# A change to a kernel

A Trainium2 kernel in Tile. Each change is traced through the code before it is run; then its result is given, and at the end why.

## The kernel

This version passes the check below. Parts that the changes do not touch are left out, as marked.

~~~python
import math
from contextlib import ExitStack
import numpy as np
import concourse.bass as bass
import concourse.tile as tile
from concourse import mybir
from concourse._compat import with_exitstack
from concourse.masks import make_identity
F32 = mybir.dt.float32
F32R = mybir.dt.float32r
I32 = mybir.dt.int32
U32 = mybir.dt.uint32
# ... lines 13 to 15 left out
PSUM = bass.MemoryType.PSUM
DRAM = bass.MemoryType.DRAM
P = 128
S = 2048
D = 128
NT = S // P
CW = 512
NC = S // CW
TC = CW // P
E = 8
NH = 16
HD = 8
NG = 4
NEG = -1.0e30
# ... lines 30 to 37 stand in the diff
def tile_macaron(ctx: ExitStack, tc: tile.TileContext, a: dict, out: bass.AP):
    nc = tc.nc
    const = ctx.enter_context(tc.tile_pool(name="const", bufs=1))
    act = None
    small = ctx.enter_context(tc.tile_pool(name="small", bufs=2))
    dram = ctx.enter_context(tc.tile_pool(name="dram", bufs=1, space=DRAM))
    loads = [nc.sync, nc.scalar, nc.gpsimd]
    turn = {"load": 0, "evac": 0, "q": 0}
# ... lines 46 to 52 stand in the diff
        if turn["evac"] % 2:
            nc.scalar.copy(dst, src)
        else:
            nc.vector.tensor_copy(dst, src)
        turn["evac"] += 1
    order = {"pinned": False}
    def pin(ins):
        if order["pinned"]:
            tc.keep_in_program_order(ins)
    def mm(dst, lhsT, rhs, start=True, stop=True):
        pin(nc.tensor.matmul(dst, lhsT=lhsT, rhs=rhs, start=start, stop=stop))
    def transpose(dst, src):
        pin(nc.tensor.transpose(dst, src, ident))
    ident = const.tile([P, P], F32, name="ident")
    make_identity(nc, ident)
    anti = const.tile([P, P], F32, name="anti")
# ... lines 69 to 73 left out
    mask_qk = const.tile([P, P], F32, name="mask_qk")
# ... lines 75 to 79 left out
    mask_kq = const.tile([P, P], F32, name="mask_kq")
# ... lines 81 to 85 left out
    ones = const.tile([P, P], F32, name="ones")
    nc.gpsimd.memset(ones, 1.0)
    iota_i = const.tile([P, E], I32, name="iota_i")
    nc.gpsimd.iota(iota_i, pattern=[[1, E]], base=0, channel_multiplier=0)
    iota = const.tile([P, E], F32, name="iota")
    nc.vector.tensor_copy(iota, iota_i)
    iota8 = const.tile([P, E], F32, name="iota8")
    nc.vector.tensor_scalar_add(iota8, iota, float(E))
    before = const.tile([P, P], F32, name="before")
    nc.gpsimd.memset(before, 0.0)
    nc.gpsimd.affine_select(
        out=before, in_=before, compare_op=ALU.is_ge, fill=1.0, base=0,
        pattern=[[-1, P]], channel_multiplier=1,
    )
    iota_xi = const.tile([P, XT], I32, name="iota_xi")
    nc.gpsimd.iota(iota_xi, pattern=[[1, XT]], base=0, channel_multiplier=0)
    iota_x = const.tile([P, XT], F32, name="iota_x")
    nc.vector.tensor_copy(iota_x, iota_xi)
    pidx_i = const.tile([P, 1], I32, name="pidx_i")
    nc.gpsimd.iota(pidx_i, pattern=[[0, 1]], base=0, channel_multiplier=1)
    pidx = const.tile([P, 1], F32, name="pidx")
    nc.vector.tensor_copy(pidx, pidx_i)
# ... lines 108 to 113 stand in the diff
            out=x[:, c * TC : (c + 1) * TC, :],
            in_=a["x"][c * CW : (c + 1) * CW, :].rearrange("(t p) d -> p t d", p=P),
        )
    def inv_sqrt(pool, var, shape, tag):
        v = pool.tile(shape, F32, tag=tag + "_v", name=tag + "_v")
        nc.vector.tensor_scalar_add(v, var, 1e-5)
        g = pool.tile(shape, I32, tag=tag + "_g", name=tag + "_g")
        nc.vector.tensor_single_scalar(g, v.bitcast(I32), 1, op=ALU.logical_shift_right)
        nc.vector.tensor_scalar(g, g, -1.0, float(0x5F3759DF), ALU.mult, ALU.add)
        r = pool.tile(shape, F32, tag=tag + "_r", name=tag + "_r")
        prev = g.bitcast(F32)
        for _ in range(3):
            h = pool.tile(shape, F32, tag=tag + "_h", name=tag + "_h")
# ... lines 127 to 131 left out
    def layernorm_chunk(src, dst, c):
        stats = small.tile([P, TC, 6], F32, tag="ln_stats", name="ln_stats")
        mv = small.tile([P, TC, 2], F32, tag="ln_mv", name="ln_mv")
        for t in range(TC):
            nc.vector.bn_stats(stats[:, t, :], src[:, c * TC + t, :])
            nc.vector.bn_aggr(mv[:, t, :], stats[:, t, :])
        rstd = inv_sqrt(small, mv[:, :, 1], [P, TC], "ln")
        for t in range(TC):
            nc.vector.tensor_scalar(
                dst[:, c * TC + t, :], src[:, c * TC + t, :],
                mv[:, t, 0:1], rstd[:, t : t + 1], ALU.subtract, ALU.mult,
            )
    def layernorm(src, dst):
        for c in range(NC):
            layernorm_chunk(src, dst, c)
    def transposed(psum, src, dst):
        for c in range(NC):
            ps = psum.tile([P, CW], F32, tag="tp", name="tp")
            for t in range(TC):
                nc.tensor.transpose(ps[:, t * P : (t + 1) * P], src[:, c * TC + t, :], ident)
            evac(dst[:, c * CW : (c + 1) * CW], ps)
    def normed(psum, want_natural=False):
        xn = act.tile([P, NT, D], F32, tag="xn", name="xn")
        layernorm(x, xn)
        xnT = act.tile([P, S], F32, tag="xnT", name="xnT")
        transposed(psum, xn, xnT)
        return xn, xnT
    def bias_rows(dst, row, n):
        mm(dst, ones[0:1, :], row.unsqueeze(1).to_broadcast([1, n, row.shape[1]]), stop=False)
    def add_to_x(c, ps, scale):
        xs = x[:, c * TC : (c + 1) * TC, :]
        nc.vector.scalar_tensor_tensor(xs, ps, scale, xs, ALU.mult, ALU.add)
    def project_to_x(psum, lhsT, weight, row, scale):
        for c in range(NC):
# ... lines 166 to 168 left out
            for t in range(TC):
                i = c * TC + t
                mm(ps[:, t, :], lhsT[:, i * P : (i + 1) * P], weight,
                   start=row is None, stop=row is None or t == TC - 1)
            add_to_x(c, ps, scale)
    def top2(pool, logits):
        NT = logits.shape[1]
        def t3(n):
            return pool.tile([P, NT, E], F32, tag="r_" + n, name="r_" + n)
        def t2(n):
            return pool.tile([P, NT], F32, tag="r_" + n, name="r_" + n)
        def wide(v):
            return v.unsqueeze(2).to_broadcast([P, NT, E])
        idx = iota.unsqueeze(1).to_broadcast([P, NT, E])
        idx8 = iota8.unsqueeze(1).to_broadcast([P, NT, E])
# ... lines 184 to 192 left out
        rest = t3("rest")
        nc.vector.scalar_tensor_tensor(rest, oh1, NEG, logits, ALU.mult, ALU.add)
        m2, i2, oh2 = first_max(rest, "2")
# ... lines 196 to 203 left out
    def l0_ffn(w):
        with tc.tile_pool(name="l0f_ps", bufs=2, space=PSUM) as psum:
            _, xnT = normed(psum)
            project_to_x(psum, xnT, w["weff"], w["l0_b"], 0.5)
    def l0_weights(pool):
        w = {n: load(pool, n) for n in ("l0_WT", "l0_VT", "l0_CT", "l0_b", "qk", "ov")}
        with tc.tile_pool(name="l0w_ps", bufs=1, space=PSUM) as psum:
            ps = psum.tile([P, D], F32, name="weff_ps")
            mm(ps, w["l0_VT"], w["l0_CT"])
# ... lines 213 to 215 left out
    def l0_attn(w):
        scale = 1.0 / math.sqrt(D)
        half = S // 2
        with ExitStack() as es:
            sb1 = es.enter_context(tc.tile_pool(name="l0a1", bufs=1))
            sb = es.enter_context(tc.tile_pool(name="l0a", bufs=2))
            zT = sb1.tile([P, S], F32, name="zT")
            v = sb1.tile([P, NT, D], F32, name="v")
            with tc.tile_pool(name="l0a_pre", bufs=2, space=PSUM) as psum:
                _, xnT = normed(psum)
                for c in range(NC):
                    ps = psum.tile([P, CW], F32, tag="tp", name="z_ps")
                    mm(ps, w["qk"], xnT[:, c * CW : (c + 1) * CW])
                    evac(zT[:, c * CW : (c + 1) * CW], ps)
                    pv = psum.tile([P, TC, D], F32, tag="pv", name="v_ps")
                    for t in range(TC):
                        i = c * TC + t
                        mm(pv[:, t, :], xnT[:, i * P : (i + 1) * P], w["ov"])
                    evac(v[:, c * TC : (c + 1) * TC, :], pv)
            ps_s = es.enter_context(tc.tile_pool(name="l0a_s", bufs=3, space=PSUM))
            ps_1 = es.enter_context(tc.tile_pool(name="l0a_1", bufs=1, space=PSUM))
            for i in range(NT):
                n = (i + 1) * P
                nh = (n + half - 1) // half
                pr = sb.tile([P, S], F32, tag="pr", name="pr")
# ... lines 241 to 243 left out
                for h in range(nh):
                    wd = min(half, n - h * half)
                    sc = ps_s.tile([P, half], F32, tag="sc", name="sc")
                    for k0 in range(0, wd, CW):
                        kw = min(CW, wd - k0)
                        mm(sc[:, k0 : k0 + kw], zT[:, i * P : (i + 1) * P],
                           xnT[:, h * half + k0 : h * half + k0 + kw])
# ... lines 251 to 255 left out
                    parts.append((sc, wd))
# ... lines 257 to 259 left out
                for h, (sc, wd) in enumerate(parts):
                    nc.scalar.activation(
                        pr[:, h * half : h * half + wd], sc[:, :wd], AF.Exp,
                        bias=nb, scale=scale, accum_out=den[:, h : h + 1],
                    )
                rd = small.tile([P, 1], F32, tag="a_rd", name="a_rd")
                nc.vector.tensor_reduce(rd, den[:, :nh], AX.X, ALU.add)
                nc.vector.reciprocal(rd, rd)
                prT = sb.tile([P, S], F32, tag="prT", name="prT")
                for k0 in range(0, i + 1, TC):
                    kn = min(TC, i + 1 - k0)
                    pt = ps_1.tile([P, CW], F32, tag="pt", name="pt")
                    for t in range(kn):
                        nc.tensor.transpose(
                            pt[:, t * P : (t + 1) * P], pr[:, (k0 + t) * P : (k0 + t + 1) * P], ident
                        )
                    evac(prT[:, k0 * P : (k0 + kn) * P], pt[:, : kn * P])
                po = ps_1.tile([P, D], F32, tag="po", name="po")
# ... lines 278 to 294 stand in the diff
            mm(pn[:, 0, :], blk, absa)
            mm(pn[:, 1, :], ones, absa)
            total = sb.tile([P, 1], F32, name="total")
            nc.vector.tensor_reduce(total, pn[:, 1, :], AX.X, ALU.add)
            big = sb.tile([P, 1], F32, name="big")
            nc.vector.tensor_scalar(big, total, 1.0 / NK, 1e-4, ALU.mult, ALU.is_gt)
            not_big = sb.tile([P, 1], F32, name="not_big")
            nc.vector.tensor_scalar(not_big, big, -1.0, 1.0, ALU.mult, ALU.add)
            an = sb.tile([P, NP], F32, name="an")
# ... lines 304 to 397 stand in the diff
            sb1 = es.enter_context(tc.tile_pool(name="m1", bufs=1))
            sb = es.enter_context(tc.tile_pool(name="m", bufs=3))
            psum = es.enter_context(tc.tile_pool(name="m_ps", bufs=2, space=PSUM))
            _, xnT = normed(psum)
            pl = psum.tile([P, NT, E], F32, tag="tp", name="pl")
            for i in range(NT):
                mm(pl[:, i, :], xnT[:, i * P : (i + 1) * P], w["l1_gT"])
            logits = sb1.tile([P, NT, E], F32, name="logits")
            nc.vector.tensor_copy(logits, pl)
            (p1, _, oh1), (p2, _, oh2) = top2(sb1, logits)
            gate = sb1.tile([P, NT, E], F32, name="gate")
            g2 = sb1.tile([P, NT, E], F32, name="g2")
            nc.vector.tensor_tensor(gate, oh1, p1.unsqueeze(2).to_broadcast([P, NT, E]), ALU.mult)
            nc.vector.tensor_tensor(g2, oh2, p2.unsqueeze(2).to_broadcast([P, NT, E]), ALU.mult)
            nc.vector.tensor_tensor(gate, gate, g2, ALU.add)
            nc.vector.tensor_scalar_mul(gate, gate, 0.5)
            for c in range(NC):
                xc = xnT[:, c * CW : (c + 1) * CW]
                for e in range(E):
                    hid = sb.tile([P, HB, CW], F32, tag="hid", name="hid")
                    for hb in range(HB):
                        p_1 = psum.tile([P, CW], F32, tag="h1", name="h1")
                        p_2 = psum.tile([P, CW], F32, tag="h2", name="h2")
                        mm(p_1, w["l1_w12T"][:, e, hb * P : (hb + 1) * P], xc)
                        mm(p_2, w["l1_w12T"][:, e, (HB + hb) * P : (HB + hb + 1) * P], xc)
# ... lines 423 to 425 left out
                    for t in range(TC):
                        for hb in range(HB):
                            mm(po[:, t, :], hid[:, hb, t * P : (t + 1) * P], w["l1_w3T"][:, e, hb, :],
# ... lines 429 to 434 left out
    def l2_weights(pool):
        w = {}
        with tc.tile_pool(name="l2i", bufs=1) as tmp:
            for n in ("l2_wgT", "l2_wuT", "l2_wdT"):
                wi = load(tmp, n, dtype=I32)
                w[n] = pool.tile(list(wi.shape), F32, tag=n, name=n)
                nc.vector.tensor_copy(w[n], wi)
                nc.vector.tensor_scalar_mul(w[n], w[n], float(np.float32(1.0 / 127.0)))
        return w
    def l2_ffn(w):
        HB = 3
        with ExitStack() as es:
            sb = es.enter_context(tc.tile_pool(name="f2", bufs=2))
            psum = es.enter_context(tc.tile_pool(name="f2_ps", bufs=2, space=PSUM))
            _, xnT = normed(psum)
            for c in range(NC):
                xc = xnT[:, c * CW : (c + 1) * CW]
                hid = sb.tile([P, HB, CW], F32, tag="hid", name="hid")
                for hb in range(HB):
                    pg = psum.tile([P, CW], F32, tag="pg", name="pg")
                    pu = psum.tile([P, CW], F32, tag="pu", name="pu")
                    mm(pg, w["l2_wgT"][:, hb * P : (hb + 1) * P], xc)
                    mm(pu, w["l2_wuT"][:, hb * P : (hb + 1) * P], xc)
# ... lines 458 to 460 left out
                for t in range(TC):
                    for hb in range(HB):
                        mm(po[:, t, :], hid[:, hb, t * P : (t + 1) * P], w["l2_wdT"][:, hb, :],
# ... lines 464 to 469 left out
    def heads_attention(es, psum, project, v_of, causal, exp_scale, finish):
        NPAIR = NH // 2
        KR = 4 * HD
        HV = HD + 1
        pp = es.enter_context(tc.tile_pool(name="pp", bufs=11))
        sp = es.enter_context(tc.tile_pool(name="hsp", bufs=2))
        ps_s = es.enter_context(tc.tile_pool(name="hs", bufs=2, space=PSUM))
        ps_o = es.enter_context(tc.tile_pool(name="ho", bufs=1, space=PSUM))
        va = va_flat[:, :, 0 : NH * HV].rearrange("p t (h r) -> p t h r", r=HV)
        def send(which, c):
# ... lines 480 to 482 left out
            d = (dq if which == "q" else dk)[c]
            for n, src in enumerate(parts):
                nc.sync.dma_start(out=d[:, n * HD : (n + 1) * HD, :], in_=src.bitcast(F32))
        def rows_of(d, j):
            return d.rearrange("(p j) r w -> j r p w", j=2)[j]
        for c in range(NC):
            send("k", c)
            for j in range(2):
                for n in range(2):
                    r = j * KD + n * 2 * HD
                    nc.sync.dma_start(
                        out=kp[r : r + 2 * HD, :, c * CW : (c + 1) * CW].bitcast(F32), in_=rows_of(dk[c], j)
# ... lines 495 to 498 left out
            evac(va[:, c * TC : (c + 1) * TC, :, 0:HD], pv.rearrange("p t (h d) -> p t h d", d=HD))
        units = [(qc, g) for qc in range(NC) for g in range(NG)]
        queries = {}
        def begin(u):
            qc, g = u
            qp = qps[turn["q"] % len(qps)]
            turn["q"] += 1
            for j in range(2):
                nc.sync.dma_start(
                    out=qp[j * KD : j * KD + KR + 2, :, :].bitcast(F32),
                    in_=rows_of(dq[qc], j)[:, 2 * g : 2 * g + 2, :],
                )
            mx = small.tile([P, TC, 4, NC], F32, tag="h_mx", name="h_mx")
            queries[u] = qp, mx
        def score(u, t, kc, p):
# ... lines 514 to 518 left out
            for j in range(2):
                r = slice(j * KD, (j + 1) * KD)
                mm(sc[:, j, :wd], qp[r, p, t * P : (t + 1) * P],
                   kp[r, 2 * g + p, kc * CW : kc * CW + wd])
            if diag:
                nc.vector.tensor_tensor(
                    sc[:, :, wd - P : wd], sc[:, :, wd - P : wd],
                    mask_qk.unsqueeze(1).to_broadcast([P, 2, P]), ALU.add,
                )
            nc.vector.tensor_reduce(mx[:, t, 2 * p : 2 * p + 2, kc], sc[:, :, :wd], AX.X, ALU.max)
        def maxima(u):
            qc, g = u
            qp, mx = queries[u]
            nk = qc + 1 if causal else NC
# ... lines 533 to 546 left out
            nc.scalar.copy(mT, pt)
            for s in range(4):
                r = (s % 2) * KD + KR
# ... lines 550 to 554 left out
        def weight(u, kb, p):
# ... lines 556 to 560 left out
            for j in range(2):
                sc = psum.tile([P, CW], F32, tag="tp", name="st")
                r = slice(j * KD, (j + 1) * KD)
                mm(sc[:, off:], kp[r, 2 * g + p, kb * P : (kb + 1) * P], qp[r, p, off:])
                tiles.append(sc)
            for sc in tiles:
# ... lines 567 to 572 left out
                weighted.setdefault((u, kb), []).append(pr)
        def accumulate(u, kb):
            qc, g = u
            nkb = (qc + 1) * TC if causal else NT
# ... lines 577 to 580 left out
            for s, pr in enumerate(weighted.pop((u, kb))):
                v0 = (4 * g + s) * HV
                mm(av[s * 32 : (s + 1) * 32, off:], va_flat[:, kb, v0 : v0 + 32],
# ... lines 584 to 586 left out
        def close(u):
# ... lines 588 to 591 left out
            nc.scalar.copy(ot, outs.pop(u))
# ... lines 593 to 598 left out
            nc.vector.reciprocal(rd, pt4[:, :, :, HD])
            nc.vector.tensor_tensor(
                contexts[qc][:, :, g * 32 : (g + 1) * 32].rearrange("p t (s d) -> p t s d", d=HD),
                pt4[:, :, :, 0:HD], rd.unsqueeze(3).to_broadcast([P, TC, 4, HD]), ALU.mult,
            )
            if g == NG - 1:
# ... lines 605 to 610 left out
                nc.scalar.copy(ctxT, ps)
# ... lines 612 to 614 left out
        for c in range(1, NC):
            send("q", c)
        scores, weights = [], []
        for u in units:
            nk = u[0] + 1 if causal else NC
            nkb = (u[0] + 1) * TC if causal else NT
# ... lines 621 to 628 left out
        last = None
        def run(tasks):
            for _, task in tasks:
                after = next(task, None)
                if after is not None:
                    waiting.append((n + after, task))
        order["pinned"] = True
        n = ns = nw = 0
        while nw < len(weights) or last or waiting:
# ... lines 638 to 656 left out
            if last and accumulate(*last):
                run([(n, close(last[0]))])
            run(due)
            last = w
# ... lines 661 to 667 left out
    def rope_attention(pre, wp, causal):
        with ExitStack() as es:
            sb1 = es.enter_context(tc.tile_pool(name=pre + "1", bufs=1))
            sb = es.enter_context(tc.tile_pool(name=pre + "2", bufs=2))
            psum = es.enter_context(tc.tile_pool(name=pre + "_ps", bufs=3, space=PSUM))
            _, xnT = normed(psum)
            cols = wp[pre + "_bcol"]
# ... lines 675 to 706 left out
            def finish(c, ctxT):
# ... lines 708 to 710 left out
                for t in range(TC):
                    mm(ps[:, t, :], ctxT[:, t * P : (t + 1) * P], wp[pre + "_o"],
                       start=False, stop=t == TC - 1)
                add_to_x(c, ps, 1.0)
            heads_attention(es, psum, project, v_of, causal, 1.0 / math.sqrt(HD), finish)
    def rope_weights(pool, pre):
        names = ("qA", "qB", "kA", "kB", "bcol", "v", "bv", "o", "bo")
        return {f"{pre}_{n}": load(pool, f"{pre}_{n}") for n in names}
    def l3_block(w):
        with ExitStack() as blk:
            keep = blk.enter_context(tc.tile_pool(name="b3", bufs=1))
            y = keep.tile([P, NT, D], F32, name="y")
            with ExitStack() as es:
                sb1 = es.enter_context(tc.tile_pool(name="b3a", bufs=1))
                sb = es.enter_context(tc.tile_pool(name="b3b", bufs=2))
                psum = es.enter_context(tc.tile_pool(name="b3_ps", bufs=3, space=PSUM))
                src, srcT = normed(psum)
                def project(which, c, hi, lo):
                    ps = psum.tile([P, CW], F32, tag="tp", name=which + "_ps")
                    mm(ps, w["b3_" + which], srcT[:, c * CW : (c + 1) * CW])
                    full = sb.tile([P, CW], F32, tag="full", name="full")
                    nc.vector.tensor_copy(full, ps)
                    if which == "q":
                        ps = psum.tile([P, CW], F32, tag="tp", name="t_ps")
                        mm(ps, w["b3_sw"], full)
# ... lines 736 to 738 left out
                    nc.scalar.copy(hi, full)
                    nc.gpsimd.tensor_tensor(lo, full, hi.bitcast(F32), ALU.subtract)
                def v_of(c):
                    ps = psum.tile([P, TC, D], F32, tag="tp", name="v_ps")
                    for t in range(TC):
                        i = c * TC + t
                        mm(ps[:, t, :], srcT[:, i * P : (i + 1) * P], w["b3_v"])
                    return ps
                def finish(c, ctxT):
                    ps = psum.tile([P, CW], F32, tag="tp", name="g_ps")
                    mm(ps, w["b3_g"], ctxT)
# ... lines 750 to 755 left out
                    for t in range(TC):
                        mm(ps[:, t, :], sg[:, t * P : (t + 1) * P], w["b3_o"])
                    ts_ = slice(c * TC, (c + 1) * TC)
                    nc.vector.tensor_tensor(y[:, ts_, :], src[:, ts_, :], ps, ALU.add)
                heads_attention(es, psum, project, v_of, False, 1.0 / math.sqrt(HD), finish)
            routed_experts(w, y)
    def routed_experts(w, y):
        with ExitStack() as es:
            sb1 = es.enter_context(tc.tile_pool(name="b3c", bufs=1))
            sb = es.enter_context(tc.tile_pool(name="b3d", bufs=2))
            fetch = es.enter_context(tc.tile_pool(name="b3f", bufs=6))
            psum = es.enter_context(tc.tile_pool(name="b3e_ps", bufs=4, space=PSUM))
            ps_h = es.enter_context(tc.tile_pool(name="b3h_ps", bufs=3, space=PSUM))
            ps_o = es.enter_context(tc.tile_pool(name="b3o_ps", bufs=1, space=PSUM))
            F = 256
            FB = F // P
            def bc(row, n):
                return row.unsqueeze(1).to_broadcast([P, n, row.shape[1]])
            def col(v, n=E):
                return v.unsqueeze(2).to_broadcast([P, v.shape[1], n])
            xx = act.tile([P, NT, D], F32, tag="xn", name="xx")
            rank = sb1.tile([P, NT], F32, name="rank")
            chosen = sb1.tile([P, NT], F32, name="chosen")
            oh = sb1.tile([P, NT, E], F32, name="oh")
            rw = sb1.tile([P, NT], F32, name="rw")
            count = sb1.tile([P, NT + 1, E], F32, name="count")
            nc.vector.memset(count[:, 0, :], 0.0)
            sel_1 = sb1.tile([2 * E, E + XT], F32, name="sel_1")
            nc.vector.tensor_scalar(sel_1[:, :E], iota[0 : 2 * E, :], pidx8[0 : 2 * E, :], None, ALU.is_equal)
            for c in range(NC):
                ts_ = slice(c * TC, (c + 1) * TC)
                xc = xx[:, ts_, :]
                layernorm_chunk(y, xx, c)
# ... lines 789 to 794 left out
                nc.scalar.copy(xT, ps)
                pl = ps_o.tile([P, TC, E], F32, tag="po", name="pl")
                for t in range(TC):
                    mm(pl[:, t, :], xT[:, t * P : (t + 1) * P], w["b3_mg"])
# ... lines 799 to 806 left out
                mm(pr[:, 0, :, :], before, oh[:, ts_, :])
                mm(pr[:, 1, :, :], ones, oh[:, ts_, :])
# ... lines 809 to 815 left out
                row = sb.tile([P, TC], F32, tag="row", name="row")
                nc.vector.scalar_tensor_tensor(row, chosen[:, ts_], float(S), rank[:, ts_], ALU.mult, ALU.add)
                row_i = sb.tile([P, TC], U32, tag="row_i", name="row_i")
                nc.vector.tensor_copy(row_i, row)
                for t in range(TC):
                    nc.gpsimd.indirect_dma_start(
                        xg[:, :], bass.IndirectOffsetOnAxis(ap=row_i[:, t : t + 1], axis=0),
# ... lines 823 to 830 left out
            def small_tile(shape, name, dtype=F32):
                return sb1.tile(shape, dtype, name=name)
            n_i = small_tile([P, E], "n_i", I32)
            nc.vector.tensor_scalar(n_i, count[:, NT, :], 1.0, -1.0, ALU.max, ALU.add)
# ... lines 835 to 841 left out
            for k, sh in enumerate((1, 2, 4)):
# ... lines 843 to 863 left out
            nc.vector.scalar_tensor_tensor(x_row, te, float(S), x_row, ALU.mult, ALU.add)
# ... lines 865 to 871 left out
            j3 = small_tile([P, NT, E], "j3")
            nc.vector.tensor_tensor(j3, oh, bc(jump, NT), ALU.mult)
            slot = small_tile([P, NT], "slot")
            nc.vector.tensor_reduce(slot, j3, AX.X, ALU.add)
            far = small_tile([P, NT], "far")
# ... lines 877 to 880 left out
            slot_i = small_tile([P, NT], "slot_i", U32)
# ... lines 882 to 884 left out
            for s0 in range(0, E + XT, TC):
# ... lines 886 to 889 left out
                nc.scalar.copy(
                    sel[:, :n, :], sel_1[:, s0 : s0 + n].unsqueeze(2).to_broadcast([2 * E, n, P])
                )
                pt = psum.tile([P, CW], F32, tag="tp", name="g_tp")
                for k in range(n):
# ... lines 895 to 897 left out
                    wts.append(wt)
                    sels.append(sel[:, k, :])
                    if s < E:
                        loads[s % 2].dma_start(out=wt, in_=a["b3_wt"][s * P : (s + 1) * P, :])
                        loads[s % 2].dma_start(out=xt, in_=xg[s * S : s * S + P, :])
                    else:
                        nc.gpsimd.indirect_dma_start(
                            xt, None, xg[:, :],
                            bass.IndirectOffsetOnAxis(ap=x_row_i[:, s - E : s - E + 1], axis=0),
                        )
                        nc.gpsimd.indirect_dma_start(
                            wt, None, a["b3_wt"],
                            bass.IndirectOffsetOnAxis(ap=w_row_i[:, s - E : s - E + 1], axis=0),
# ... lines 911 to 914 left out
                for k in range(n):
                    if k % 2 == 0:
                        phs.append(ps_h.tile([P, 2, F], F32, tag="ph", name="ph"))
                    ph = phs[-1][:, k % 2, :]
                    mm(ph, sels[k], b_1, stop=False)
                    mm(ph, gT[:, k * P : (k + 1) * P], wts[k][:, 0:F], start=False)
# ... lines 921 to 942 left out
                for k in range(n):
                    mm(po[:, k, :], sels[k], b_2, stop=False)
                    for fb in range(FB):
                        mm(po[:, k, :], hT[:, fb, k, :], wts[k][:, F + fb * D : F + (fb + 1) * D],
# ... lines 947 to 952 left out
            for c in range(NC):
                yg = fetch.tile([P, TC, D], F32, tag="yg", name="yg", bufs=3)
                for t in range(TC):
                    i = c * TC + t
                    nc.gpsimd.indirect_dma_start(
                        yg[:, t, :], None, og[:, :],
                        bass.IndirectOffsetOnAxis(ap=slot_i[:, i : i + 1], axis=0),
# ... lines 960 to 965 left out
                xs = x[:, c * TC : (c + 1) * TC, :]
                nc.vector.tensor_tensor(xs, xs, bc(w["b3_n2b"], TC), ALU.add)
                layernorm_chunk(y, y, c)
                z = y[:, c * TC : (c + 1) * TC, :]
                nc.vector.tensor_tensor(z, z, bc(w["b3_n2g"], TC), ALU.mult)
                nc.vector.tensor_tensor(xs, xs, z, ALU.add)
    def l3_weights(pool):
        names = ("q", "k", "sw", "v", "g", "gb", "o", "mg")
        w = {f"b3_{n}": load(pool, f"b3_{n}") for n in names}
        nc.vector.tensor_scalar_mul(w["b3_gb"], w["b3_gb"], 0.5)
        for n in ("n1g", "n1b", "n2g", "n2b", "rs", "mgb"):
            row = a[f"b3_{n}"]
            w[f"b3_{n}"] = load(pool, f"b3_{n}", src=row.partition_broadcast(P))
        for n in ("n2g", "n2b"):
            nc.vector.tensor_scalar_mul(w[f"b3_{n}"], w[f"b3_{n}"], 0.5)
        with tc.tile_pool(name="b3bias", bufs=1) as tmp:
            for n in ("b1", "b2"):
                full = load(tmp, f"b3_{n}")
                t = pool.tile([2 * E, full.shape[1]], F32R, tag=f"b3_{n}s", name=f"b3_{n}s")
                lo = tmp.tile(list(full.shape), F32R, tag=f"lo_{n}", name=f"lo_{n}")
                nc.scalar.copy(t[0:E, :], full)
                nc.vector.tensor_tensor(lo, full, t[0:E, :].bitcast(F32), ALU.subtract)
# ... lines 988 to 1013 stand in the diff
        qps = [pool.tile([P, 2, CW], F32R, name=f"qp{k}") for k in range(4)]
        n = KD - 4 * HD
        for j in range(2):
            r = slice(j * KD + 4 * HD, (j + 1) * KD)
            for c in range(NC):
                nc.sync.dma_start(
                    out=kp[r, :, c * CW : (c + 1) * CW].bitcast(F32),
                    in_=rest[0:n, :].unsqueeze(1).to_broadcast([n, NH // 2, CW]),
                )
            for qp in qps:
                nc.sync.dma_start(
                    out=qp[r, :, :].bitcast(F32), in_=rest[2 : n + 2, :].unsqueeze(1).to_broadcast([n, 2, CW])
                )
        nc.gpsimd.memset(va_flat, 1.0)
        return kp, va_flat, qps
    w3p = ctx.enter_context(tc.tile_pool(name="w3p", bufs=1))
# ... lines 1030 to 1048 stand in the diff
    act = ctx.enter_context(tc.tile_pool(name="act2", bufs=1))
    l2_ffn(w2)
    rope_attention("l2", w2, False)
    l2_ffn(w2)
    l3_block(w3)
    rope_attention("l3", w3, True)
    l3_block(w3)
    for c in range(NC):
        loads[c % 2].dma_start(
            out=out[c * CW : (c + 1) * CW, :].rearrange("(t p) d -> p t d", p=P),
            in_=x[:, c * TC : (c + 1) * TC, :],
        )
def _ordered(w, order):
    w = np.asarray(w)
    return w.reshape(*w.shape[:-1], NH, HD)[..., order].reshape(w.shape)
def _rope_tables(ang):
    half = HD // 2
    cos = np.empty((NH, HD, S), np.float32)
    sin = np.empty((NH, HD, S), np.float32)
    cos[:, :half], cos[:, half:] = np.cos(ang).T, np.cos(ang).T
    sin[:, :half], sin[:, half:] = -np.sin(ang).T, np.sin(ang).T
    return cos.reshape(D, S), sin.reshape(D, S)
def _layout(i):
    f = np.float32
    half = HD // 2
    same = list(range(HD))
    swap = same[half:] + same[:half]
    odd_a = [2 * d for d in range(half)] + [2 * d + 1 for d in range(half)]
    odd_b = odd_a[half:] + odd_a[:half]
# ... lines 1078 to 1087 stand in the diff
        "l0_WT": i["L0_ffn_W"].T, "l0_VT": i["L0_ffn_V_r"].T, "l0_CT": i["L0_ffn_C"].T,
        "l0_b": i["L0_ffn_b"].reshape(1, D),
        "shift": shift,
        "aT": i["L1_attn_a"].reshape(NP, P).T,
        "bT": i["L1_attn_b"].reshape(NP, P).T,
        "cT": i["L1_attn_c"].reshape(NP, P).T,
        "l1_gT": i["L1_ffn_gate_w"].T,
        "l1_w12T": i["L1_ffn_w12"].transpose(2, 0, 1),
        "l1_w3T": i["L1_ffn_w3"].reshape(E, D, 2, P).transpose(3, 0, 2, 1),
        "l2_wgT": i["L2_ffn_w_gate"].T, "l2_wuT": i["L2_ffn_w_up"].T,
        "l2_wdT": i["L2_ffn_w_down"].reshape(D, 3, P).transpose(2, 1, 0),
    }
    r["l2_cos"], r["l2_sin"] = _rope_tables(pos * inv2)
    r["l3_cos"], r["l3_sin"] = _rope_tables(pos * inv3)
    for pre, nm, t, oa, ob in (
        ("l2", "L2_attn", False, same, swap), ("l3", "L3_attn", True, odd_a, odd_b),
    ):
        w = {n: (i[f"{nm}_W{n}"].T if t else i[f"{nm}_W{n}"]) for n in "qkvo"}
        for n in "qk":
            r[f"{pre}_{n}A"], r[f"{pre}_{n}B"] = _ordered(w[n], oa), _ordered(w[n], ob)
        r[f"{pre}_bcol"] = np.stack(
# ... lines 1109 to 1113 left out
    sw = np.zeros((NH, HD, NH, HD), f)
    for h in range(NH):
        sw[h, :, h, :] = i["L3_ffn_scale_w"][h][:, None]
    r |= {
# ... lines 1118 to 1125 left out
        "b3_wt": np.concatenate([
# ... lines 1127 to 1132 left out
    return {n: np.ascontiguousarray(v) for n, v in r.items()}
def kernel(**inputs):
# ... lines 1135 to 1137 left out
    laid = _layout({n: np.asarray(v) for n, v in inputs.items()})
    arrays, aps = {}, {}
    for name, v in laid.items():
        arrays[f"in_{name}"] = v
        aps[name] = nc.dram_tensor(f"in_{name}", v.shape, mybir.dt.from_np(v.dtype), kind="ExternalInput").ap()
    out = nc.dram_tensor("out_0", (S, D), F32, kind="ExternalOutput").ap()
# ... lines 1144 to 1146 left out
    return np.asarray(r.results[0]["out_0"]).reshape(1, S, D)
~~~

## The check

Each version is built for the chip and then run in the instruction-level simulator with its race detector on. The run must end, and the outputs must be finite and agree with the reference within bounds. A version can fail by a data race, a semaphore race, a deadlock, NaN or inf, wrong values, a read of memory that it has not written, or a refusal by the build. The simulator fills memory that was never written with NaN and refuses most reads of bytes that still belong to an earlier tile. Tile gives a tile its slot at its first write; tiles of one tag take their slots in the order in which the code first writes them, while other ready work may be reordered; a deadlock over slots is found when the kernel is built.

## Change 1, to the kernel above

~~~diff
--- before.py
+++ after.py
@@ -30,8 +30,7 @@
 NK = 32
 KD = 64
 NP = NK // 2
-KLEN = 2304
-KPAD = P - 1
+NK_SCAN = 4
 XT = (S - 1) // P
 WTN = 516
 @with_exitstack
@@ -46,7 +45,7 @@
     def load(pool, name, dtype=F32, src=None):
         src = a[name] if src is None else src
         t = pool.tile(list(src.shape), dtype, tag="w_" + name, name="w_" + name)
-        loads[turn["load"] % 3].dma_start(out=t, in_=src)
+        loads[2 * (turn["load"] % 2)].dma_start(out=t, in_=src)
         turn["load"] += 1
         return t
     def evac(dst, src):
@@ -108,6 +107,10 @@
     nc.vector.tensor_single_scalar(pidx_i, pidx_i, E - 1, op=ALU.bitwise_and)
     pidx8 = const.tile([P, 1], F32, name="pidx8")
     nc.vector.tensor_copy(pidx8, pidx_i)
+    kr_in = []
+    for n in ("shift", "aT", "bT", "cT"):
+        kr_in.append(const.tile(list(a[n].shape), F32, name=n))
+        loads[len(kr_in) % 2].dma_start(out=kr_in[-1], in_=a[n])
     x = const.tile([P, NT, D], F32, name="x")
     for c in range(NC):
         loads[c % 2].dma_start(
@@ -278,17 +281,23 @@
                 for kb in range(i + 1):
                     mm(po, prT[:, kb * P : (kb + 1) * P], v[:, kb, :], start=kb == 0, stop=kb == i)
                 nc.vector.scalar_tensor_tensor(x[:, i, :], po, rd, x[:, i, :], ALU.mult, ALU.add)
-    def krylov(kd):
+    def krylov(pool, ins):
+        left = pool.tile([P, NP, P], F32, name="left")
+        rightT = pool.tile([P, NP, P], F32, name="rightT")
+        powers = [pool.tile([P, NP, KD], F32, name=f"power{k}") for k in range(NK_SCAN)]
+        kd = dram.tile([NK, 2 * P], F32, name="kd")
+        tz = pool.tile([P, NK, P], F32, name="tz")
         with ExitStack() as es:
             sb = es.enter_context(tc.tile_pool(name="kr", bufs=1))
             mats = es.enter_context(tc.tile_pool(name="kr_m", bufs=2))
-            ps_m = es.enter_context(tc.tile_pool(name="kr_ps", bufs=5, space=PSUM))
+            ps_m = es.enter_context(tc.tile_pool(name="kr_ps", bufs=2, space=PSUM))
             ps_v = es.enter_context(tc.tile_pool(name="kr_pv", bufs=2, space=PSUM))
-            shift, aT, bT, cT = (load(sb, n) for n in ("shift", "aT", "bT", "cT"))
+            shift, aT, bT, cT = ins
+            half = [slice(j * KD, (j + 1) * KD) for j in range(2)]
             blk = sb.tile([P, P], F32, name="blk")
             nc.vector.memset(blk, 0.0)
-            nc.vector.memset(blk[0:KD, 0:KD], 1.0)
-            nc.vector.memset(blk[KD:P, KD:P], 1.0)
+            for r in half:
+                nc.vector.memset(blk[r, r], 1.0)
             absa = sb.tile([P, NP], F32, name="absa")
             nc.scalar.activation(absa, aT, AF.Abs)
             pn = ps_v.tile([P, 2, NP], F32, tag="kv", name="pn")
@@ -304,94 +313,122 @@
             nc.vector.tensor_scalar(an, pn[:, 0, :], big, not_big, ALU.mult, ALU.add)
             nc.vector.reciprocal(an, an)
             nc.vector.tensor_tensor(an, an, aT, ALU.mult)
-            A = mats.tile([P, NP, P], F32, tag="A", name="A")
-            nc.vector.tensor_copy(A, shift.unsqueeze(1).to_broadcast([P, NP, P]))
-            nc.vector.tensor_copy(A[0:KD, :, KD - 1], an[0:KD, :])
-            nc.vector.tensor_copy(A[KD:P, :, P - 1], an[KD:P, :])
-            AT = mats.tile([P, NP, P], F32, tag="AT", name="AT")
-            for q in range(0, NP, TC):
-                ps = ps_m.tile([P, TC, P], F32, tag="km", name="at_ps")
-                for t in range(TC):
-                    nc.tensor.transpose(ps[:, t, :], A[:, q + t, :], ident)
-                evac(AT[:, q : q + TC, :], ps)
-            L = sb.tile([P, NP, KD], F32, name="L")
-            nc.vector.tensor_copy(L[:, :, 0], cT)
-            NR = S // KD
-            R = sb.tile([P, NP, NR], F32, name="R")
-            nc.vector.tensor_copy(R[:, :, 0], bT)
+            A = mats.tile([P, NP, KD], F32, tag="A", name="A")
+            nc.vector.tensor_copy(A, shift.unsqueeze(1).to_broadcast([P, NP, KD]))
+            nc.vector.tensor_copy(A[:, :, KD - 1], an)
+            def by_head(n, lhsT, rhs, pool=None, tag="km"):
+                ps = (pool or ps_m).tile([P, NP, n], F32, tag=tag, name=tag)
+                for p in range(NP):
+                    for r in half:
+                        mm(ps[r, p, :], lhsT(p, r), rhs(p, r))
+                return ps
+            def halves_out(dst, ps):
+                m = NP // 2
+                nc.vector.tensor_copy(dst[:, 0:m, :], ps[:, 0:m, :])
+                nc.scalar.copy(dst[:, m:NP, :], ps[:, m:NP, :])
+            AT = mats.tile([P, NP, KD], F32, tag="AT", name="AT")
+            halves_out(AT, by_head(KD, lambda p, r: A[r, p, :], lambda p, r: ident[r, r]))
+            right = sb.tile([P, NP, P], F32, name="right")
+            nc.vector.tensor_copy(right[:, :, 0], bT)
+            ps = by_head(1, lambda p, r: A[r, p, :], lambda p, r: cT[r, p : p + 1], ps_v, "kv")
+            nc.vector.tensor_copy(left[:, :, 0], ps[:, :, 0])
             def grow(vecs, mat, n):
-                ps = ps_v.tile([P, NP, n], F32, tag="kv", name="kv")
-                for p in range(NP):
-                    mm(ps[:, p, :], mat[:, p, :], vecs[:, p, 0:n])
-                evac(vecs[:, :, n : 2 * n], ps)
-            def squared(lhsT, rhs, tag):
-                new = mats.tile([P, NP, P], F32, tag=tag, name=tag)
-                for q in range(0, NP, TC):
-                    ps = ps_m.tile([P, TC, P], F32, tag="km", name="sq_ps")
-                    for t in range(TC):
-                        mm(ps[:, t, :], lhsT[:, q + t, :], rhs[:, q + t, :])
-                    evac(new[:, q : q + TC, :], ps)
-                return new
+                ps = by_head(n, lambda p, r: mat[r, p, :], lambda p, r: vecs[r, p, 0:n], ps_v, "kv")
+                if n < 4:
+                    evac(vecs[:, :, n : 2 * n], ps)
+                else:
+                    halves_out(vecs[:, :, n : 2 * n], ps)
+            def squared(lhsT, rhs, dst):
+                halves_out(dst, by_head(KD, lambda p, r: lhsT[r, p, :], lambda p, r: rhs[r, p, :]))
             power = 1
             while True:
-                if power < KD:
-                    grow(L, A, power)
+                if power <= KD:
+                    grow(left, A, power)
+                    grow(right, AT, power)
+                power *= 2
+                last = power == P << (NK_SCAN - 1)
+                A2 = None
+                if not last:
+                    A2 = mats.tile([P, NP, KD], F32, tag="A", name="A")
+                    squared(AT, A, A2)
+                if power < P:
+                    AT2 = mats.tile([P, NP, KD], F32, tag="AT", name="AT")
                 else:
-                    grow(R, AT, power // KD)
-                power *= 2
-                if power == S:
+                    AT2 = powers[(power // P).bit_length() - 1]
+                squared(A, AT, AT2)
+                A, AT = A2, AT2
+                if last:
                     break
-                A2 = squared(AT, A, "A") if 2 * power < S else None
-                AT = squared(A, AT, "AT")
-                A = A2
-            Rb = sb.tile([P, NP, KD], F32, name="Rb")
-            nc.vector.memset(Rb, 0.0)
-            nc.vector.tensor_copy(Rb[0:KD, :, 0:NR], R[0:KD, :, :])
-            nc.vector.tensor_copy(Rb[KD:P, :, NR : 2 * NR], R[KD:P, :, :])
-            kk = sb.tile([P, NP // 2, KD], F32, name="kk")
-            ps = ps_m.tile([P, NP // 2, KD], F32, tag="km", name="kk_ps")
+            cz = sb.tile([P, NP, NK], F32, name="cz")
+            nc.gpsimd.memset(cz, 0.0)
             for p in range(NP):
-                r0 = (p % 2) * KD
-                mm(ps[r0 : r0 + KD, p // 2, :], Rb[:, p, :], L[:, p, :])
-            nc.vector.tensor_copy(kk, ps)
-            zero = sb.tile([NK, KPAD], F32, name="zero")
-            nc.vector.memset(zero, 0.0)
-            nc.sync.dma_start(out=kd[:, 0:KPAD], in_=zero)
-            rows = kd.rearrange("(q s) m -> s q m", s=4)
-            for s in range(4):
+                for j, r in enumerate(half):
+                    nc.gpsimd.tensor_copy(cz[r, p, 2 * p + j : 2 * p + j + 1], cT[r, p : p + 1])
+            ps = ps_v.tile([NK, P], F32, tag="kv", name="kk_ps")
+            for p in range(NP):
+                mm(ps, cz[:, p, :], right[:, p, :], start=p == 0, stop=p == NP - 1)
+            kk = sb.tile([NK, 2 * P], F32, name="kk")
+            nc.vector.memset(kk, 0.0)
+            nc.vector.tensor_copy(kk[:, P - 1 : 2 * P - 1], ps)
+            nc.sync.dma_start(out=kd[:, :], in_=kk)
+            for q in range(0, NK, 8):
                 nc.sync.dma_start(
-                    out=rows[s][:, KPAD : KPAD + S].rearrange("q (j i) -> j q i", i=KD),
-                    in_=kk[s * NR : (s + 1) * NR, :, :],
+                    out=tz[:, q : q + 8, :],
+                    in_=bass.AP(tensor=kd.tensor, offset=kd.offset + q * 2 * P, ap=[[1, P], [2 * P, 8], [1, P]]),
                 )
-    def l1_conv(kd):
-        HP = 8
+            for q in range(0, NP, TC):
+                ps = ps_m.tile([P, TC, P], F32, tag="km", name="rt_ps")
+                for t in range(TC):
+                    transpose(ps[:, t, :], right[:, q + t, :])
+                evac(rightT[:, q : q + TC, :], ps)
+        return left, rightT, powers, tz
+    def l1_conv(left, rightT, powers, tz):
         DH = D // NK
         with ExitStack() as es:
             sb1 = es.enter_context(tc.tile_pool(name="cv1", bufs=1))
-            sb = es.enter_context(tc.tile_pool(name="cv", bufs=4))
             psum = es.enter_context(tc.tile_pool(name="cv_ps", bufs=2, space=PSUM))
+            psw = es.enter_context(tc.tile_pool(name="cv_pw", bufs=2, space=PSUM))
             xn = act.tile([P, NT, D], F32, tag="xn", name="xn")
-            layernorm(x, xn)
             rev = sb1.tile([P, NT, D], F32, name="rev")
             for c in range(NC):
+                layernorm_chunk(x, xn, c)
                 ps = psum.tile([P, TC, D], F32, tag="rv", name="rev_ps")
                 mm(ps, anti, xn[:, c * TC : (c + 1) * TC, :])
                 evac(rev[:, c * TC : (c + 1) * TC, :], ps)
-            for hg in range(NK // HP):
-                py = psum.tile([P, NT, HP * DH], F32, tag="py", name="py")
-                for hh in range(HP):
-                    h = hg * HP + hh
-                    tz = sb.tile([P, S], F32, tag="tz", name="tz")
-                    loads[h % 2].dma_start(
-                        out=tz,
-                        in_=bass.AP(tensor=kd.tensor, offset=kd.offset + h * KLEN, ap=[[1, P], [1, S]]),
-                    )
-                    for dl in range(NT):
-                        mm(py[:, dl:, hh * DH : (hh + 1) * DH], tz[:, dl * P : (dl + 1) * P],
-                           rev[:, : NT - dl, h * DH : (h + 1) * DH],
-                           start=dl == 0, stop=dl == NT - 1)
-                xs = x[:, :, hg * HP * DH : (hg + 1) * HP * DH]
-                nc.vector.tensor_tensor(xs, py, xs, ALU.add)
+            half = [slice(j * KD, (j + 1) * KD) for j in range(2)]
+            m = NP // 2
+            state = sb1.tile([P, NP, NT, DH], F32, name="state")
+            for q in range(2):
+                ps = psw.tile([P, m, NT, DH], F32, tag="pw", name="pw")
+                for k in range(m):
+                    p = q * m + k
+                    for j, r in enumerate(half):
+                        h = 2 * p + j
+                        mm(ps[r, k, :, :], rightT[:, p, r], rev[:, :, h * DH : (h + 1) * DH])
+                evac(state[:, q * m : (q + 1) * m, :, :], ps)
+            for s in range(NK_SCAN):
+                n = NT - (1 << s)
+                for q in range(2):
+                    ps = psw.tile([P, m, NT, DH], F32, tag="pw", name="pw")
+                    for k in range(m):
+                        p = q * m + k
+                        for r in half:
+                            mm(ps[r, k, 0:n, :], powers[s][r, p, :], state[r, p, 0:n, :])
+                    dst = state[:, q * m : (q + 1) * m, NT - n : NT, :]
+                    nc.vector.tensor_tensor(dst, dst, ps[:, :, 0:n, :], ALU.add)
+            pairs = x.rearrange("p t (q j d) -> p t q j d", j=2, d=DH)
+            for q in range(2):
+                py = [psum.tile([P, NT, m, DH], F32, tag=f"py{j}", name=f"py{j}") for j in range(2)]
+                for k in range(m):
+                    p = q * m + k
+                    for j in range(2):
+                        h = 2 * p + j
+                        mm(py[j][:, :, k, :], tz[:, h, :], rev[:, :, h * DH : (h + 1) * DH], stop=False)
+                    for j, r in enumerate(half):
+                        mm(py[j][:, 1:, k, :], left[r, p, :], state[r, p, 0 : NT - 1, :], start=False)
+                for j in range(2):
+                    xs = pairs[:, :, q * m : (q + 1) * m, j, :]
+                    nc.vector.tensor_tensor(xs, py[j], xs, ALU.add)
     def l1_ffn(w):
         HB = 2
         with ExitStack() as es:
@@ -988,26 +1025,26 @@
                 nc.sync.dma_start(out=t[E : 2 * E, :].bitcast(F32), in_=lo.bitcast(F32))
                 w[f"b3_{n}s"] = t
         return w
-    kd = dram.tile([NK, KLEN], F32, name="kd")
     xg = dram.tile([E * S, D], F32, name="xg")
     og = dram.tile([(E + XT) * P, D], F32, name="og")
-    with tc.tile_pool(name="zero", bufs=1) as tmp:
-        zero = tmp.tile([P, 2048], F32, name="zero")
-        nc.vector.memset(zero, 0.0)
-        for k in range(E):
-            loads[k % 2].dma_start(
-                out=xg[k * S : (k + 1) * S, :].rearrange("(p r) d -> p (r d)", p=P), in_=zero
-            )
     rest = dram.tile([KD, CW], F32, name="rest")
     dk = [dram.tile([NH, 2 * HD, CW], F32, name=f"dk{c}") for c in range(NC)]
     dq = [dram.tile([NH, 4 * HD + 2, CW], F32, name=f"dq{c}") for c in range(NC)]
-    with tc.tile_pool(name="zero2", bufs=1) as tmp:
-        zero = tmp.tile([KD, 2, CW], F32, name="zero2")
-        nc.vector.memset(zero, 0.0)
-        for c in range(NC):
-            nc.sync.dma_start(out=dq[c][:, 4 * HD :, :], in_=zero[0:NH, :, :])
-        nc.vector.memset(zero[0:2, 0, :], 1.0)
-        nc.sync.dma_start(out=rest, in_=zero[:, 0, :])
+    def zero_tables():
+        with tc.tile_pool(name="zero", bufs=1) as tmp:
+            zero = tmp.tile([P, 2048], F32, name="zero")
+            nc.vector.memset(zero, 0.0)
+            for k in range(E):
+                nc.sync.dma_start(
+                    out=xg[k * S : (k + 1) * S, :].rearrange("(p r) d -> p (r d)", p=P), in_=zero
+                )
+        with tc.tile_pool(name="zero2", bufs=1) as tmp:
+            zero = tmp.tile([KD, 2, CW], F32, name="zero2")
+            nc.vector.memset(zero, 0.0)
+            for c in range(NC):
+                nc.sync.dma_start(out=dq[c][:, 4 * HD :, :], in_=zero[0:NH, :, :])
+            nc.vector.memset(zero[0:2, 0, :], 1.0)
+            nc.sync.dma_start(out=rest, in_=zero[:, 0, :])
     def head_buffers(pool):
         kp = pool.tile([P, NH // 2, S], F32R, name="kp")
         va_flat = pool.tile([P, NT, NH * (HD + 1) + 32], F32, name="va")
@@ -1030,19 +1067,20 @@
     w2p = ctx.enter_context(tc.tile_pool(name="w2p", bufs=1))
     with tc.tile_pool(name="w1p", bufs=1) as w1p:
         w1 = l0_weights(w1p)
+        conv = krylov(w1p, kr_in)
         for n in ("l1_gT", "l1_w12T", "l1_w3T"):
             w1[n] = load(w1p, n)
-        w2 = l2_weights(w2p)
-        w2.update(rope_weights(w2p, "l2"))
-        w3 = l3_weights(w3p)
-        w3.update(rope_weights(w3p, "l3"))
-        krylov(kd)
         with tc.tile_pool(name="act1", bufs=1) as act:
             l0_ffn(w1)
+            w2 = l2_weights(w2p)
+            w2.update(rope_weights(w2p, "l2"))
+            w3 = l3_weights(w3p)
+            w3.update(rope_weights(w3p, "l3"))
+            zero_tables()
             l0_attn(w1)
             l0_ffn(w1)
             l1_ffn(w1)
-            l1_conv(kd)
+            l1_conv(*conv)
             l1_ffn(w1)
     heads = ctx.enter_context(tc.tile_pool(name="heads", bufs=1))
     kp, va_flat, qps = head_buffers(heads)
@@ -1078,10 +1116,10 @@
     pos = np.arange(S, dtype=f)[:, None]
     inv2 = f(1.0) / f(10000.0) ** (np.arange(half, dtype=f) / f(half))
     inv3 = f(10000.0) ** (-np.arange(0, HD, 2, dtype=f) / f(HD))
-    shift = np.zeros((P, P), f)
+    shift = np.zeros((P, KD), f)
     for r in range(P):
         if r % KD:
-            shift[r, r - 1] = 1.0
+            shift[r, r % KD - 1] = 1.0
     r = {
         "x": i["L0_attn_input_data"].reshape(S, D),
         "qk": i["L0_attn_qk"], "ov": i["L0_attn_ov"],
~~~

### Trace

1. The diff in order.
   - Constants: `KLEN` and `KPAD` go, `NK_SCAN = 4` comes.
   - `load` alternates sync and gpsimd.
   - `kr_in` puts shift, aT, bT and cT in `const`.
   - `krylov` is rewritten: block-diagonal matmuls through `by_head`, PSUM tags `km` and `kv` (2 bufs each), outputs `left`, `rightT`, `powers`, `tz` in `w1p`, and `kd` becomes [32, 256] in DRAM.
   - `l1_conv` becomes a chunked scan with tags `rv`, `py0`, `py1`, `pw`.
   - The zero fills move into `zero_tables()`, and the main sequence is reordered.
   - The host's `shift` becomes [128, 64].

2. Companion matrix. `shift[r, r % KD - 1] = 1.0` fills columns 0..62 only. `A[:, :, KD - 1]` then takes `an`. Each half of the partitions holds one head's 64x64 block, equal to the old diagonal block. `blk[r, r]` sets the same two squares as before.

3. The power loop by hand. `left[:, :, 0]` is A^T c. `grow(left, A, n)` multiplies by A^T raised to n, so column k is (A^T)^(k+1) c. `right` column k is A^k b.
   - Trip 1: power 1, columns 1:2 are written, then A^2.
   - The trip at power 64 writes columns 64:128, so all 128 columns exist. Power becomes 128, and `(1).bit_length() - 1` is 0, so `powers[0]` = (A^T)^128.
   - Then 256 and 512 fill indices 1 and 2. At 1024 `last` holds, since 128 << 3 is 1024; `powers[3]` is written and A2 is not needed.
   No read precedes its write.

4. Slots. Tags `A` and `AT` have two buffers. The third A tile needs the first one's slot; all readers of the first precede it and depend on nothing later. `kv` and `km` tiles are drained by VectorE or ScalarE reads that depend on nothing later. No cycle forms.

5. PSUM space. `by_head(KD)` is 16*64*4 = 4096 bytes, two banks; with two buffers `km` takes 4 banks. `kv` at n = 64 also takes 4. The total is 8 of 8, and the pool of `l0_weights` has closed. In `l1_conv`, `rv`, `py0` and `py1` are 2048 bytes each, six banks with two buffers, and `pw` (8*16*4*4 = 2048) takes two: 8 again. It fits exactly.

6. Do the two halves in `by_head` collide in one bank? `mm(ps[r, p, :], lhsT(p, r), rhs(p, r))` uses partitions 0..63 for both operands and output, then 64..127. These are array tiles (0,0) and (64,64), different row tiles writing one bank. The Trainium skill's PSUM page quotes a warning against different row tiles in one bank at the same time, but describes each bank of each partition as a separate RAM. It measured the collision of row tiles within one bank x quadrant. Here one matmul writes quadrants 0 and 1, the other 2 and 3, so no bank x quadrant is shared. A checker stricter than that would be the way this fails; the printed lines do not show one.

7. Does a copy collide with another? `halves_out` reads with VectorE and ScalarE. At n = 64 the halves are banks 0 and 1. At n = 4 to 32 both are in one bank, where read against read also collides on the chip. Tile orders two engines on the same bank of one tensor, so the pair is serialised.

8. Accumulation bits in `py`. Each k issues `mm(py[j][:, :, k, :], tz..., stop=False)` with start, clearing the bank's bits, then `left` with `start=False` onto columns 1: of the same k. Could k = 1's start run before k = 0's `left`? Both touch one bank of one tile on TensorE; Tile keeps queue order for such a pair. Between a k's two matmuls into `py0` only the other tile is started. The PSUM page says clearing affects bits, not data, so finished k values stay. The `left` matmuls of row tiles 0 and 64 go to `py0` and `py1`, separate banks.

9. The `kk` path. `cz[r, p, 2*p + j]` places c for head 2p+j; the accumulation over 16 p, start at p = 0, gives row h = c^T A^k b, k = 0..127. `kk` is zeroed over 256 columns, and columns 127..254 take the kernel. The `tz` read has partition step 1, head step 256, inner step 1: largest column 127 + 127 = 254, in bounds and written. The DRAM write and read share the tile `kd`, whose ordering belongs to Tile.

10. Convolution. `anti` reverses each block, so row j holds u[127-j]. `tz` at (j, i) holds k[i+j-127], the causal local term. `rightT[:, p, r]` gives state = sum of A^k b u[127-k], the block-end state. The transpose of [state, time] gives [time, state], so the slice is right. The scan has n = 15, 14, 12, 8; each adds A^(128*2^s) times the earlier state at distance 2^s. Each half q is read into PSUM in full before its in-place add, and the other half holds other heads. Output block t takes c^T A^(i+1) state[t-1], whose k = 0, i = 0 term is k[1]. This matches the full kernel.

11. Operand shapes. `xs` of `pairs` is [128, 16, 8, 4] with steps 128, 8, 1: three free dims, one PSUM input. The context multiplication of heads attention uses the same rank. GpSimd touches only SBUF (`cz`, `cT`). Matmul outputs reach at most 64 columns in `pw` and `py`, and 128 in `kk_ps`.

12. SBUF. `left` 8 KiB, `rightT` 8, `powers` 16 and `tz` 16 add 48 KiB to `w1p`. Of the stages that hold them, the heaviest, `l0_attn`, adds 16 for `act1` and about 48 of its own; with weights near 45 and constants near 15 it is around 170, well below about 208 KiB. Some weight shapes are left out, so this is an estimate.

13. Moved writes. `zero_tables()` runs before `head_buffers` reads `rest`, and before `dq` and `xg` are used after `act1`. `w2` and `w3` are filled before `l2_ffn`. `conv` is made before `l1_conv`. `load` and `kr_in` use issuing queues that accept plain DMAs.

14. Numerics. A is normalised as before, and the old loop also formed powers up to 1024, so growth is bounded similarly.

15. Forecast: no fault follows from the printed lines. The riskiest access is the pair of row tiles in one bank in `by_head` and the scan; `ps[r, ...]` with r equal on operands and output keeps their quadrants apart. A pass is expected, with a bank conflict as the main remaining possibility.

Verdict before the run: it passes the check (chance of passing: 75 in 100).

### Result

The version passed the check. It also gave the right result on a Trainium2 chip.

## Why change 1 passed

A near version failed with a data race:

~~~text
PsumBankConflict: PSUM bank conflict (core 0): PE WRITE(py_4306) and the earlier PE WRITE(py_4306) both use PSUM bank 2, partitions 0-31, and nothing orders them: the earlier instruction is PE instruction #2157 and engine PE is only synchronized with PE instructions through #2139. PSUM collision: two Tensor Engine matmuls from different row tiles (stationary operands at SBUF partitions 0 and 64, tiling mode 64x128) write the same PSUM bank quadrant (partitions 0-127 and 0-127) without ordering. The PE array runs different row tiles of one tiling mode concurrently; on trn2 this is NRT error 1004 (PSUM_COLLISION) at 4 or more fp32 columns per matmul and silently wrong sums at 1-2 columns.
[cut]
~~~

From that version to this one:

~~~diff
--- before.py
+++ after.py
@@ -384,5 +384,4 @@
         return left, rightT, powers, tz
     def l1_conv(left, rightT, powers, tz):
-        HP = 8
         DH = D // NK
         with ExitStack() as es:
@@ -418,14 +417,17 @@
                     dst = state[:, q * m : (q + 1) * m, NT - n : NT, :]
                     nc.vector.tensor_tensor(dst, dst, ps[:, :, 0:n, :], ALU.add)
-            for hg in range(NK // HP):
-                py = psum.tile([P, NT, HP * DH], F32, tag="py", name="py")
-                for hh in range(HP):
-                    h = hg * HP + hh
-                    p, r = h // 2, half[h % 2]
-                    cols = slice(hh * DH, (hh + 1) * DH)
-                    mm(py[:, :, cols], tz[:, h, :], rev[:, :, h * DH : (h + 1) * DH], stop=False)
-                    mm(py[:, 1:, cols], left[r, p, :], state[r, p, 0 : NT - 1, :], start=False)
-                xs = x[:, :, hg * HP * DH : (hg + 1) * HP * DH]
-                nc.vector.tensor_tensor(xs, py, xs, ALU.add)
+            pairs = x.rearrange("p t (q j d) -> p t q j d", j=2, d=DH)
+            for q in range(2):
+                py = [psum.tile([P, NT, m, DH], F32, tag=f"py{j}", name=f"py{j}") for j in range(2)]
+                for k in range(m):
+                    p = q * m + k
+                    for j in range(2):
+                        h = 2 * p + j
+                        mm(py[j][:, :, k, :], tz[:, h, :], rev[:, :, h * DH : (h + 1) * DH], stop=False)
+                    for j, r in enumerate(half):
+                        mm(py[j][:, 1:, k, :], left[r, p, :], state[r, p, 0 : NT - 1, :], start=False)
+                for j in range(2):
+                    xs = pairs[:, :, q * m : (q + 1) * m, j, :]
+                    nc.vector.tensor_tensor(xs, py[j], xs, ALU.add)
     def l1_ffn(w):
         HB = 2
~~~

The weakest place is the carry term of `l1_conv`. `left[r, p, :]` is a 64-row stationary at SBUF partition 0 or 64, and its output covers all 128 partitions. Two such matmuls of different `r` therefore share every quadrant if they share a bank.

What keeps it right is `py = [psum.tile([P, NT, m, DH], F32, tag=f"py{j}", name=f"py{j}") for j in range(2)]` with `mm(py[j][:, 1:, k, :], left[r, p, :], ...)`. Each tile is 16·8·4·4 = 2048 bytes, one bank, and `j` ties `py0` to row tile 0 and `py1` to row tile 64.

The near version used one `py` with `p, r = h // 2, half[h % 2]`, so both row tiles wrote one bank. Its message names stationaries at partitions 0 and 64, mode 64x128, PSUM bank 2. The pair is likely the `left` matmuls of neighbouring heads; source lines are not named. There a full-row `tz` matmul stood between them in program order, and the checker still found no ordering.

The rule comes from the message, and the Trainium skill's PSUM page agrees: different row tiles of one tiling mode may not write one bank and quadrant unordered. `by_head` and the scan also use both row tiles in one bank, but write `ps[r, ...]`, so partitions 0-63 and 64-127 stay in different quadrants. The simulator and the chip run both passed.

The trace in hindsight. Step 8 decided it: "The `left` matmuls of row tiles 0 and 64 go to `py0` and `py1`, separate banks" is exactly the line the near version lacked. Recounted: `km` 4 banks plus `kv` 4, `py0`, `py1` and `rv` 6 plus `pw` 2, scan lengths 15, 14, 12, 8, and largest `tz` column 254 all agree with the code.

Step 15 ranked the `by_head` and scan pair as the riskiest, though the near failure lay in `py`. The result settles step 6's doubt about a stricter checker: row tiles in different quadrants of one bank passed. Step 12's weight total rested on left-out shapes; the build accepted the space.

To carry over. When matmuls contract over half the partitions at different start partitions, check whether their outputs share a PSUM bank and quadrant; where the output spans all 128 partitions, look for a separate PSUM bank per row tile, or a wait or an explicit drain between them, because other TensorE work between them did not count as ordering here.
